# Semaphore ordering of the in-place Winograd weight sums on the Vector engine

A Trainium2 kernel in raw Bass, reviewed for correctness before it was run.

## The reference

~~~python
import numpy as np
import jax
import jax.numpy as jnp
def _softmax(x, axis=-1):
    return jax.nn.softmax(x, axis=axis)
def _gelu(x):
    return jax.nn.gelu(x, approximate=True)
def _silu(x):
    return jax.nn.silu(x)
def _sigmoid(x):
    return jax.nn.sigmoid(x)
def _layernorm(x, axis=-1, eps=1e-05):
    m = jnp.mean(x, axis=axis, keepdims=True)
    v = jnp.var(x, axis=axis, keepdims=True)
    return (x - m) / jnp.sqrt(v + eps)
def _scatter_add(tgt, idx, src, axis=0):
    return tgt.at[idx].add(src)
def _segment_sum(src, seg, n):
    return jax.ops.segment_sum(src, seg, n)
kernel_name = 'mk_xattn_ffn_d1_seqx_r4_d72389'
def setup_inputs(seed: int=0):
    np.random.seed(seed)
    _w = jnp.asarray
    def _rec_inputs():
        import jax
        import jax.numpy as jnp
        _rk = jax.random.key(seed)
        x = -0.0003929 + 0.9999 * jax.random.normal(jax.random.fold_in(_rk, 1), (16, 128, 1024), jnp.float32)
        _lenS = 128 - jax.random.randint(jax.random.fold_in(_rk, 7), (16,), 0, max(1, 128 // 4) + 1, jnp.int32)
        _lenS2 = 128 - jax.random.randint(jax.random.fold_in(_rk, 8), (16,), 0, max(1, 128 // 4) + 1, jnp.int32)
        _ctx_1024P = jax.random.normal(jax.random.fold_in(_rk, 11), (16, 16, 256), jnp.float32)
        _ctx_1024c = jax.random.dirichlet(jax.random.fold_in(_rk, 511), 0.3 * jnp.ones((16,), jnp.float32), (16, 128))
        _ctx_1024t = jnp.einsum('bsk,bkd->bsd', _ctx_1024c, _ctx_1024P)
        _ctx_1024t = _ctx_1024t * jax.lax.rsqrt(jnp.mean(jnp.square(_ctx_1024t)) + 1e-12) * 0.953939
        ctx_1024 = -1.39393e-06 + 0.999914 * (_ctx_1024t + 0.3 * jax.random.normal(jax.random.fold_in(_rk, 611), (16, 128, 256), jnp.float32))
        return (x, ctx_1024)
    x, ctx_1024 = _rec_inputs()
    def _L0_xattn_setup():
        import jax, jax.numpy as jnp
        import numpy as np
        import math
        DIM_V = 128
        key = jax.random.key(seed)
        k1, k2, k3, k4, k5, k6 = jax.random.split(key, 6)
        B, C, N, M = (8, DIM_V, 1024, 256)
        pcd_up = jax.random.normal(k1, (B, C, N), dtype=jnp.float32)
        pcd_down = jax.random.normal(k2, (B, C, M), dtype=jnp.float32)
        s = 1.0 / math.sqrt(C)
        Wq = jax.random.normal(k3, (C, C), dtype=jnp.float32) * s
        Wk = jax.random.normal(k4, (C, C), dtype=jnp.float32) * s
        Wv = jax.random.normal(k5, (C, C), dtype=jnp.float32) * s
        Wskip = jax.random.normal(k6, (C, C), dtype=jnp.float32) * s
        return {'pcd_up': pcd_up, 'pcd_down': pcd_down, 'Wq': Wq, 'Wk': Wk, 'Wv': Wv, 'Wskip': Wskip}
    _L0_xattn_all = _L0_xattn_setup()
    _L0_xattn_in = {k: v for k, v in _L0_xattn_all.items() if k in ('Wq', 'Wk', 'Wv', 'Wskip')}
    del _L0_xattn_all
    def _L0_ffn_setup():
        import jax, jax.numpy as jnp
        import numpy as np
        GROUP = 64
        def dequantize(W_q, scale, zero):
            out, half = W_q.shape
            hi = W_q >> 4 & 15
            lo = W_q & 15
            w = jnp.stack([hi, lo], axis=-1).reshape(out, half * 2).astype(scale.dtype)
            w = w.reshape(out, -1, GROUP)
            w = (w - zero[:, :, None]) * scale[:, :, None]
            return w.reshape(out, half * 2)
        key = jax.random.key(seed)
        ks = jax.random.split(key, 10)
        hidden, inter = (1024, 2752)
        B, S = (4, 256)
        x = jax.random.normal(ks[0], (B, S, hidden), dtype=jnp.float32)
        gate_Wq = jax.random.randint(ks[1], (inter, hidden // 2), 0, 64, dtype=jnp.int32)
        up_Wq = jax.random.randint(ks[2], (inter, hidden // 2), 0, 64, dtype=jnp.int32)
        down_Wq = jax.random.randint(ks[3], (hidden, inter // 2), 0, 64, dtype=jnp.int32)
        gate_scale = jax.random.uniform(ks[4], (inter, hidden // GROUP)) * 0.01 + 0.0001
        gate_zero = jax.random.uniform(ks[5], (inter, hidden // GROUP)) * 15.0
        up_scale = jax.random.uniform(ks[6], (inter, hidden // GROUP)) * 0.01 + 0.0001
        up_zero = jax.random.uniform(ks[7], (inter, hidden // GROUP)) * 15.0
        down_scale = jax.random.uniform(ks[8], (hidden, inter // GROUP)) * 0.01 + 0.0001
        down_zero = jax.random.uniform(ks[9], (hidden, inter // GROUP)) * 15.0
        return {'x': x, 'gate_Wq': gate_Wq, 'up_Wq': up_Wq, 'down_Wq': down_Wq, 'gate_scale': gate_scale, 'gate_zero': gate_zero, 'up_scale': up_scale, 'up_zero': up_zero, 'down_scale': down_scale, 'down_zero': down_zero}
    _L0_ffn_all = _L0_ffn_setup()
    _L0_ffn_in = {k: v for k, v in _L0_ffn_all.items() if k in ('gate_Wq', 'up_Wq', 'down_Wq', 'gate_scale', 'gate_zero', 'up_scale', 'up_zero', 'down_scale', 'down_zero')}
    del _L0_ffn_all
    return {'x': x, 'ctx_1024': ctx_1024, 'L0_xattn_Wq': _L0_xattn_in['Wq'], 'L0_xattn_Wk': _L0_xattn_in['Wk'], 'L0_xattn_Wv': _L0_xattn_in['Wv'], 'L0_xattn_Wskip': _L0_xattn_in['Wskip'], 'L0_ffn_gate_Wq': _L0_ffn_in['gate_Wq'], 'L0_ffn_up_Wq': _L0_ffn_in['up_Wq'], 'L0_ffn_down_Wq': _L0_ffn_in['down_Wq'], 'L0_ffn_gate_scale': _L0_ffn_in['gate_scale'], 'L0_ffn_gate_zero': _L0_ffn_in['gate_zero'], 'L0_ffn_up_scale': _L0_ffn_in['up_scale'], 'L0_ffn_up_zero': _L0_ffn_in['up_zero'], 'L0_ffn_down_scale': _L0_ffn_in['down_scale'], 'L0_ffn_down_zero': _L0_ffn_in['down_zero']}
def reference(x, ctx_1024, L0_xattn_Wq, L0_xattn_Wk, L0_xattn_Wv, L0_xattn_Wskip, L0_ffn_gate_Wq, L0_ffn_up_Wq, L0_ffn_down_Wq, L0_ffn_gate_scale, L0_ffn_gate_zero, L0_ffn_up_scale, L0_ffn_up_zero, L0_ffn_down_scale, L0_ffn_down_zero):
    import jax
    import jax.numpy as jnp
    def _L0_xattn_ref(pcd_up, pcd_down, Wq, Wk, Wv, Wskip):
        import jax, jax.numpy as jnp
        import numpy as np
        import math
        DIM_V = 128
        q = jnp.einsum('oc,bcn->bon', Wq, pcd_up)
        k = jnp.einsum('oc,bcm->bom', Wk, pcd_down)
        v = jnp.einsum('oc,bcm->bom', Wv, pcd_down)
        C = q.shape[1]
        scale = jnp.sqrt(jnp.asarray(C, dtype=q.dtype))
        energy = jnp.einsum('bcn,bcm->bnm', q, k) / scale
        attention = jax.nn.softmax(energy, axis=-1)
        x = jnp.einsum('bnm,bcm->bcn', attention, v)
        skip = jnp.einsum('oc,bcn->bon', Wskip, pcd_up)
        return skip + x
    def _L0_ffn_ref(x, gate_Wq, up_Wq, down_Wq, gate_scale, gate_zero, up_scale, up_zero, down_scale, down_zero):
        import jax, jax.numpy as jnp
        import numpy as np
        GROUP = 64
        def dequantize(W_q, scale, zero):
            out, half = W_q.shape
            hi = W_q >> 4 & 15
            lo = W_q & 15
            w = jnp.stack([hi, lo], axis=-1).reshape(out, half * 2).astype(scale.dtype)
            w = w.reshape(out, -1, GROUP)
            w = (w - zero[:, :, None]) * scale[:, :, None]
            return w.reshape(out, half * 2)
        Wg = dequantize(gate_Wq, gate_scale, gate_zero)
        Wu = dequantize(up_Wq, up_scale, up_zero)
        Wd = dequantize(down_Wq, down_scale, down_zero)
        g = jnp.einsum('bsh,ih->bsi', x, Wg)
        u = jnp.einsum('bsh,ih->bsi', x, Wu)
        h = jax.nn.silu(g) * u
        return jnp.einsum('bsi,hi->bsh', h, Wd)
    x = x + _L0_xattn_ref(_layernorm(x, axis=-1), ctx_1024, L0_xattn_Wq, L0_xattn_Wk, L0_xattn_Wv, L0_xattn_Wskip)
    x = x + _L0_ffn_ref(_layernorm(x, axis=-1), L0_ffn_gate_Wq, L0_ffn_up_Wq, L0_ffn_down_Wq, L0_ffn_gate_scale, L0_ffn_gate_zero, L0_ffn_up_scale, L0_ffn_up_zero, L0_ffn_down_scale, L0_ffn_down_zero)
    return x
_drawn_inputs = setup_inputs
def setup_inputs(seed=0):
    import zlib
    import numpy as np
    out = dict(_drawn_inputs(seed))
    spreads = {}
    factors = {}
    for name, (base, spread) in spreads.items():
        noise = np.random.default_rng([zlib.crc32(name.encode()), seed]).standard_normal(out[name].shape)
        drawn = base * np.exp(spread * noise) if base else spread * noise
        out[name] = jnp.asarray(drawn.astype(out[name].dtype))
    for name, factor in factors.items():
        out[name] = (out[name] * factor).astype(out[name].dtype)
    return out
~~~

## The kernel before

This version failed with a data race:

~~~text
RaceCondition: Single-core race (core 0)
WRITE(raw) without proper synchronization with prior op READ(raw) which is DVE instruction #390, but this WRITE is only synchronized with DVE instructions through #385.
Prior Instruction I-5905 : DVE TensorTensor wait:S[s_weight_hi]>=6 out=[dt.float16@w_gu1_set+4096:[[7168, 128], [1, 1024]]] in=[dt.float32@raw_set:[[1024, 128], [1, 1024]], dt.float16@w_gu1_set+512:[[7168, 128], [1, 1024]]] op=AluOpType.subtract  update:S[s_weight_lo]++1
Current Instruction I-5906 : DVE TensorTensor out=[dt.float32@raw_set+512:[[1024, 128], [1, 512]]] in=[dt.float32@quant_set+512:[[1024, 128], [1, 512]], dt.float32@raw_set+512:[[1024, 128], [1, 512]]] op=AluOpType.add  update:S[s_comb]++1
~~~

Parts that the change does not touch are left out, as marked.

~~~python
from contextlib import ExitStack
import numpy as np
import concourse.bass as bass
from concourse import mybir
F32 = mybir.dt.float32
F16 = mybir.dt.float16
BF16 = mybir.dt.bfloat16
I32 = mybir.dt.int32
ALU = mybir.AluOpType
ACT = mybir.ActivationFunctionType
X_AXIS = mybir.AxisListType.X
P = 128
B, C, N = 16, 128, 1024
M = 256
INTER = 2752
GROUP = 64
EPS = 1e-5
NT = N // P
NTH = NT // 2
H = N // 2
TOK = B * C
J = N // 256
PAIRS = INTER // 256
HALF = P // 2
WARM_UP = 10
EARLY = 1
JW = 1024
QG = P // (GROUP // 2)
NOUT = 512
W11, W12, W22, S2, S3, S4, S1 = range(7)
X11, X21, X22, T1, T2, T3, T4 = range(7)
NOP = 7
GROUPS = 2
QUADS = 4
GT = TOK // GROUPS
XROWS = 5
STAGES = 4
# ... lines 38 to 46 left out
STEPS = B + 1
LATE = [(6, T3), (6, T4), (7, X21), (7, X22), (7, T1), (7, T2), (7, T3), (7, T4)]
UNITS = [u for i in range(STEPS) for u in units_of_step(i)] + LATE
NTH_UNIT = {u: n for n, u in enumerate(UNITS)}
UNITS_BEFORE = [sum(len(units_of_step(j)) for j in range(i)) for i in range(STEPS + 1)]
def build(nc, x, ctx_in, att_weights, packed, grids, scales, zeros, out):
    ctx = ExitStack()
    with ctx:
        def sb(name, shape, dt):
            return ctx.enter_context(nc.sbuf_tensor(name, shape, dt))
        def sem(name):
            return ctx.enter_context(nc.semaphore(name))
# ... lines 59 to 102 left out
        ps = ctx.enter_context(nc.psum_tensor("ps", [P, 8, 512], F32))
# ... lines 104 to 146 left out
        s_weight = sem("s_weight")
        s_comb = sem("s_comb")
        s_weight_hi = sem("s_weight_hi")
        s_weight_lo = sem("s_weight_lo")
        s_p1 = sem("s_p1")
        s_p6 = sem("s_p6")
# ... lines 153 to 185 left out
        def _(sp):
# ... lines 187 to 206 left out
            def load_raw(job, done):
                wait(sp, s_weight_lo, done)
                sp.dma_start(raw[:, :], packed[job, :, :]).then_inc(s_raw_in, 16)
            def load_raw_d(job, done):
                wait(sp, s_weight_lo, done)
                sp.dma_start(raw_d[:, :], packed[job, :, :]).then_inc(s_raw_d_in, 16)
            load_batch(0)
# ... lines 214 to 305 left out
        def _(pe):
# ... lines 307 to 411 left out
            def product(e, g, w, xb, bank, fresh):
# ... lines 413 to 419 left out
                return mm
            def instance(n, idx, lo, after, block_ready):
                e, g = idx // 2, idx % 2
                a, b, c = (ps[:, 3 * (idx % 2) + k, :] for k in range(3))
                if g == 0:
                    pe.wait_ge(s_weight_lo, lo + 1)
                wait(pe, s_silu0, n - 1)
                block_ready(X11)
                product(e, g, W11, X11, a, True).then_inc(s_p1, 1)
                after(0)
                if g == 0:
                    pe.wait_ge(s_weight_lo, lo + 3)
                wait(pe, s_c21, n - 1)
                block_ready(T2)
# ... lines 434 to 443 left out
                if g == 0:
                    pe.wait_ge(s_weight_lo, lo + 4)
                wait(pe, s_c12, n - 1)
                block_ready(T1)
# ... lines 448 to 479 left out
            def first_tiles(p):
                def after(at):
                    if 1 <= at <= 5:
                        if at == 1:
                            pe.wait_ge(s_weight_lo, 10 * p + 10)
                        down_tile(p, 0, at - 1, six)
                return after
# ... lines 487 to 522 left out
            def y_block(g, th):
                at = 2 * g + th
                if at == 0:
                    pe.wait_ge(s_weight_lo, 10 * PAIRS + 6)
                bank = ps[:, at, :]
                if at == 0:
# ... lines 529 to 560 left out
            y_block(1, 0)
            pe.wait_ge(s_weight_lo, 10 * PAIRS + 8)
            for t in range(QUADS):
                last_down(0, t)
# ... lines 565 to 570 left out
        def _(act):
# ... lines 572 to 637 left out
            def plain_hi(weight, e):
# ... lines 639 to 641 left out
                act.copy(w_hi(e, W12, 2), r).then_inc(s_weight_hi, 1)
            def mixed_hi(comb, e):
                act.wait_ge(s_comb, comb + 3)
                act.copy(w_hi(e, S2, 2), q).then_inc(s_weight_hi, 1)
                act.wait_ge(s_comb, comb + 4)
                act.copy(w_hi(e, S4, 2), r).then_inc(s_weight_hi, 1)
            def down_hi(weight):
# ... lines 649 to 657 left out
            for i in range(1, STEPS):
                if i == 10:
                    step(i, lambda: plain_hi(0, 0))
                elif i == 14:
                    step(i, lambda: mixed_hi(0, 0))
                else:
                    step(i)
# ... lines 665 to 756 left out
                    if at == 5:
                        wait(act, s_down, 32 * p)
                        down_hi(6 * p + 4)
                return work
            def next_up(p):
                def work(at):
                    if at == 0:
                        act.wait_ge(s_p3, 4 * p + 2)
                        plain_hi(6 * p + 6, 0)
                    if at == 4:
                        mixed_hi(8 * p + 8, 0)
                return work
            act.wait_ge(s_store[4], 16 * len(range(4, B, XROWS)))
            instance(0, 0, 0, nothing, late_blocks, first_second_up)
            instance(1, 1, 0, end_of(0, 0, 0), last_block, second_up_and_down(0))
            instance(2, 2, 0, end_of(1, 1, 0), nothing, nothing)
            for n in range(XROWS):
                act.wait_ge(s_store[n], 16 * len(range(n, B, XROWS)))
            instance(3, 3, 0, end_of(2, 2, 0), first_tiles(0), next_up(0))
            def pair(p, body):
                done = 2 * B * (p - 1)
                instance(4 * p, 0, done + 8, end_of(4 * p - 1, 3, 0), middle_tiles(p - 1), second_up(p))
                instance(4 * p + 1, 1, done + 24, end_of(4 * p, 0, done + 16), last_tiles(p - 1),
                         second_up_and_down(p))
                if body:
                    instance(4 * p + 2, 2, done + 32, end_of(4 * p + 1, 1, done + 32), nothing, nothing)
                    instance(4 * p + 3, 3, 0, end_of(4 * p + 2, 2, 0), first_tiles(p), next_up(p))
            with nc.Fori(1, PAIRS, 1, engines=[act.engine], hint_back_edge=True) as p:
                pair(p, True)
            n0 = 4 * PAIRS
            all_tiles = 2 * B * PAIRS
            def y_weights(at):
                if at == 4:
                    act.wait_ge(s_p3, 4 * PAIRS)
                    for nib, src in enumerate((q, r)):
                        act.wait_ge(s_weight, 6 * PAIRS + 3 + nib)
                        act.copy(w_hi(1, nib, 1), src[:, 0:512]).then_inc(s_weight_hi, 1)
            def x_down_hi(at):
                if at == 5:
                    act.wait_ge(s_down, all_tiles)
                    act.wait_ge(s_weight, 6 * PAIRS + 5)
                    act.copy(w_d[:, 0, 0, :], q).then_inc(s_weight_hi, 1)
            instance(n0, 0, all_tiles - 24, end_of(n0 - 1, 3, 0), middle_tiles(PAIRS - 1), y_weights)
            instance(n0 + 1, 1, all_tiles - 8, end_of(n0, 0, all_tiles - 16), last_tiles(PAIRS - 1), x_down_hi)
            def y_silu(at):
                act.wait_ge(s_y, at + 1)
                if at < 2:
                    act.wait_ge(s_lo0, n0 + 1 + at)
                else:
                    act.wait_ge(s_ylo, at - 1)
                act.activation(act_h[0:HALF, at % 2, :], ps[0:HALF, at, :], ACT.Silu,
                               scale=pow2[0:HALF, 8:9]).then_inc(s_ysilu, 1)
            def y_hi(at):
                cols = slice(512 * at, 512 * at + 512)
                act.wait_ge(s_yh, at + 1)
                act.copy(h_hi[HALF:P, 1, cols], act_h[0:HALF, at % 2, :])
                act.copy(h_hi[0:HALF, 1, cols], act_h[0:HALF, at % 2, :]).then_inc(s_yhi, 1)
            silu1(n0 + 1, 1)
            y_silu(0)
            hi1(n0 + 1, 1, all_tiles)
            y_hi(0)
            act.wait_ge(s_weight, 6 * PAIRS + 6)
            act.copy(w_d[:, 0, 1, :], q).then_inc(s_weight_hi, 1)
            y_silu(1)
            y_hi(1)
            y_silu(2)
            d0 = B * PAIRS
            evict(d0, 0)
            y_hi(2)
            for t in range(1, 4):
                evict(d0 + t, t)
            y_silu(3)
            evict(d0 + 4, 4)
            y_hi(3)
            for t in range(5, B):
                evict(d0 + t, t)
        @block.vector
        def _(dve):
            def extremes():
                dve.wait_ge(s_grids_in, 96)
                for k in range(6):
                    last = dve.tensor_reduce(pow2[:, k:k + 1], grids_all[:, k, :], X_AXIS, ALU.max,
                                             apply_absolute_value=True)
                last.then_inc(s_extreme, 1)
            def after(ins):
                count[0] += 1
                ins.then_inc(s_pow2, 1)
                dve.wait_ge(s_pow2, count[0])
            count = [0]
            def powers_of_two():
                dve.wait_ge(s_extreme_all, 1)
                after(dve.tensor_tensor(pow2_tmp[:, 0:4:3], pow2_tmp[:, 0:4:3], pow2_tmp[:, 1:5:3], ALU.max))
                after(dve.tensor_scalar(pow2_tmp[:, 3:6:2], pow2_tmp[:, 3:6:2], 15.0, None, ALU.add))
                after(dve.tensor_tensor(pow2_tmp[:, 0:3:2], pow2_tmp[:, 0:3:2], pow2_tmp[:, 3:6:2], ALU.mult))
                after(dve.tensor_scalar(pow2_tmp[:, 6:8], pow2_tmp[:, 0:3:2], 2.0 ** -60, None, ALU.max))
                bits = pow2_tmp[:, 6:8].bitcast(I32)
                after(dve.tensor_scalar(bits, bits, 0x7F800000, None, ALU.bitwise_and))
                after(dve.reciprocal(pow2[:, 6:8], pow2_tmp[:, 6:8]))
                after(dve.tensor_scalar(pow2[:, 9:10], pow2[:, 6:7], 2.0 ** -19, None, ALU.mult))
                after(dve.tensor_scalar(pow2[:, 6:7], pow2[:, 6:7], 2.0 ** 12, None, ALU.mult))
                after(dve.tensor_scalar(pow2[:, 7:8], pow2[:, 7:8], 2.0 ** 14, None, ALU.mult))
                after(dve.tensor_scalar(pow2[:, 8:9], pow2_tmp[:, 6:7], 2.0 ** -12, None, ALU.mult))
                after(dve.tensor_tensor(pow2[:, 10:11], pow2_tmp[:, 6:7], pow2_tmp[:, 6:7], ALU.mult))
                after(dve.tensor_scalar(pow2[:, 10:11], pow2[:, 10:11], pow2_tmp[:, 7:8], 2.0 ** -7,
                                        ALU.mult, ALU.mult))
            def wait_carrier():
                dve.memset(carrier[:, :], 0.0)
            def row_stats(which, b):
                wait_carrier()
                for k in range(2):
                    st = dve.bn_stats(stats[:, which, k, :], row(b)[:, 512 * k:512 * k + 512])
                st.then_inc(s_stat[which], 1)
                dve.wait_ge(s_stat[which], b + 1)
                wait_carrier()
                dve.bn_aggr(mv[:, which, b % 2, :], stats[:, which, :, :].rearrange("p a b -> p (a b)")
                            ).then_inc(s_mv[which], 1)
            def normalize(which, b):
                dst, done = ((xn, s_xn), (xn2, s_xn2))[which]
                dve.wait_ge(s_rstd[which], b + 1)
                if which == 1 and b >= 2:
                    dve.wait_ge(s_mixed, 4 * (b // 2))
                dve.tensor_scalar(dst[:, b % 2, :], row(b), mv[:, which, b % 2, 0:1], rstd[:, which, b % 2:b % 2 + 1],
                                  ALU.subtract, ALU.mult).then_inc(done, 1)
            def x_arrived(i):
                dve.wait_ge(s_x_in[i % 2], 16 * (i // 2) + 16)
            def maxima(b, f):
                dve.wait_ge(s_energy, 2 * b + f + 1)
                dve.tensor_reduce(neg_max[:, f, :], ps_e[f], X_AXIS, ALU.max, negate=True).then_inc(s_max, 1)
            def block_lo(unit):
                k, u = unit
                dve.wait_ge(s_xt_hi, NTH_UNIT[unit] + 1)
                dve.tensor_tensor(xt[:, u, 1, :, P * k:P * k + P], ps_m.rearrange("p (j r) -> p j r", j=J),
                                  xt[:, u, 0, :, P * k:P * k + P], ALU.subtract).then_inc(s_xt_lo, 1)
            def add_attention(b, f):
                part = row(b)[:, H * f:H * f + H]
                dve.tensor_tensor(part, ps_o, part, ALU.add).then_inc(s_res, 1)
            def inverse_total(b, f):
                dve.wait_ge(s_exp, 2 * b + f + 1)
                dve.reciprocal(inv_total[:, f, :], total[:, f, :]).then_inc(s_inv, 1)
            def step(i, meanwhile=None):
                a, v, r0, kv = stages(i)
                units = units_of_step(i)
                slots = [None] * (4 - len(units)) + units if i % 2 else units + [None] * (4 - len(units))
                if i % 2 == 0 and len(units) == 1:
                    slots = [None, None, units[0], None]
                if a:
                    maxima(i, 0)
                if slots[0]:
                    block_lo(slots[0])
                if r0:
                    normalize(1, i - 2)
                if slots[1]:
                    block_lo(slots[1])
                if kv and i != 0:
                    x_arrived(i + 1)
                    row_stats(0, i + 1)
                if v:
                    dve.wait_ge(s_att, 2 * (i - 1) + 1)
                    add_attention(i - 1, 0)
                if slots[2]:
                    block_lo(slots[2])
                if a:
                    inverse_total(i, 0)
                    maxima(i, 1)
                if slots[3]:
                    block_lo(slots[3])
                if meanwhile:
                    meanwhile()
                if v:
                    dve.wait_ge(s_att, 2 * (i - 1) + 2)
                if kv and i != 0:
                    normalize(0, i + 1)
                if v:
                    add_attention(i - 1, 1)
                    dve.wait_ge(s_res, 2 * (i - 1) + 2)
                    row_stats(1, i - 1)
                if a:
                    inverse_total(i, 1)
            q_int, r_int, d_int = quant[:, :], raw[:, :], raw_d[:, :]
            q, r, rd = (t.bitcast(F32) for t in (q_int, r_int, d_int))
            q0, q1, r0_, r1 = q[:, 0:512], q[:, 512:1024], r[:, 0:512], r[:, 512:1024]
            def w_half(e, wp, first, n):
                return w_gu[e][:, wp, first:first + n, :].rearrange("p o n -> p (o n)")
            def nibbles(src, nibble):
                dve.tensor_scalar(q_int, src, 4, 15, ALU.logical_shift_right, ALU.bitwise_and).then_inc(s_nibble, 1)
                dve.tensor_scalar(src, src, 15, None, ALU.bitwise_and).then_inc(s_nibble, 1)
            def minus_zero(t_int, n, cols=slice(0, JW)):
                dve.wait_ge(s_nibble, n)
                dve.tensor_tensor(t_int.bitcast(F32)[:, cols], t_int[:, cols], grid[:, 1, cols],
                                  ALU.subtract).then_inc(s_minus_zero, 1)
            def times_scale(t, n, power, cols=slice(0, JW)):
                dve.wait_ge(s_minus_zero, n)
                dve.scalar_tensor_tensor(out=t[:, cols], in0=t[:, cols], scalar=pow2[:, power:power + 1],
                                         in1=grid[:, 0, cols], op0=ALU.mult, op1=ALU.mult).then_inc(s_weight, 1)
            def lo_of(dst, src, hi, n):
                dve.wait_ge(s_weight_hi, n)
                dve.tensor_tensor(dst, src, hi, ALU.subtract).then_inc(s_weight_lo, 1)
            def plain_lo(e, hi):
                lo_of(w_half(e, 1, W11, 1), q0, w_half(e, 0, W11, 1), hi + 1)
                lo_of(w_half(e, 1, W12, 2), r, w_half(e, 0, W12, 2), hi + 2)
            def first_sums():
                dve.tensor_tensor(r1, q1, r1, ALU.add).then_inc(s_comb, 1)
                dve.tensor_tensor(q1, q0, q1, ALU.subtract).then_inc(s_comb, 1)
            def second_sums(comb):
                dve.wait_ge(s_comb, comb + 1)
                dve.tensor_tensor(q0, r1, q0, ALU.subtract).then_inc(s_comb, 1)
                dve.wait_ge(s_comb, comb + 3)
                dve.tensor_tensor(r0_, r0_, q0, ALU.subtract).then_inc(s_comb, 1)
            def mixed_lo(e, hi):
                lo_of(w_half(e, 1, S2, 2), q, w_half(e, 0, S2, 2), hi + 3)
                lo_of(w_half(e, 1, S4, 2), r, w_half(e, 0, S4, 2), hi + 4)
            for b in range(2):
                x_arrived(b)
                row_stats(0, b)
                normalize(0, b)
            def first_raw():
                dve.wait_ge(s_raw_in, 16)
                nibbles(r_int, 0)
            def first_minus(nib):
                dve.wait_ge(s_grid_in, 16 * QG)
                minus_zero((q_int, r_int)[nib], nib + 1)
            first_job = {
                2: powers_of_two,
                4: first_raw,
                5: lambda: first_minus(0),
                6: lambda: first_minus(1),
                7: lambda: times_scale(q, 1, 6),
                8: lambda: times_scale(r, 2, 6),
                11: lambda: plain_lo(0, 0),
                12: first_sums,
                13: lambda: second_sums(0),
                14: lambda: mixed_lo(0, 0),
            }
            step(0)
            extremes()
            for i in range(1, STEPS):
                step(i, first_job.get(i))
            def bank(idx, k):
                return ps[:, 3 * (idx % 2) + k, :]
            def u1_out(n, idx):
                dve.wait_ge(s_p6, n + 1)
                dve.wait_ge(s_m1, n + 1)
                dve.tensor_tensor(u1[:, idx % 2, :], bank(idx, 1), m1s[:, idx % 2, :], ALU.add).then_inc(s_u1, 1)
            def u2_out(n, idx):
                dve.wait_ge(s_p7, n + 1)
                dve.tensor_tensor(u2[:, idx % 2, :], bank(idx, 1), m1s[:, idx % 2, :], ALU.add).then_inc(s_u2, 1)
            def c22_out(n, idx):
                dve.wait_ge(s_p5, n + 1)
                dve.wait_ge(s_u2, n + 1)
                dve.tensor_tensor(u2[:, idx % 2, :], bank(idx, 2), u2[:, idx % 2, :], ALU.add).then_inc(s_c22, 1)
            def c21_out(n, idx):
                dve.wait_ge(s_p4, n + 1)
                dve.tensor_tensor(m1s[:, idx % 2, :], bank(idx, 1), m1s[:, idx % 2, :], ALU.add).then_inc(s_c21, 1)
            def c12_out(n, idx):
                dve.wait_ge(s_p3, n + 1)
                dve.tensor_tensor(u1[:, idx % 2, :], bank(idx, 2), u1[:, idx % 2, :], ALU.add).then_inc(s_c12, 1)
            def h0_out(n, idx):
                a = act_h[:, idx % 2, :]
                dve.wait_ge(s_c21, n + 1)
                dve.wait_ge(s_silu0, n + 1)
                dve.scalar_tensor_tensor(out=a, in0=m1s[:, idx % 2, :], scalar=pow2[:, 9:10], in1=a,
                                         op0=ALU.mult, op1=ALU.mult).then_inc(s_h0, 1)
            def h1_out(n, idx):
                a = u1[:, idx % 2, :]
                dve.wait_ge(s_silu1, n + 1)
                dve.scalar_tensor_tensor(out=a, in0=u2[:, idx % 2, :], scalar=pow2[:, 9:10], in1=a,
                                         op0=ALU.mult, op1=ALU.mult).then_inc(s_h1, 1)
            def lo0(n, idx):
                e, g = idx // 2, idx % 2
                cols = slice(GT * g, GT * g + 512)
                dve.wait_ge(s_hi0, n + 1)
                dve.tensor_tensor(h_lo[:, e, cols], act_h[:, idx % 2, :], h_hi[:, e, cols], ALU.subtract
                                  ).then_inc(s_lo0, 1)
            def lo1(n, idx):
                e, g = idx // 2, idx % 2
                cols = slice(GT * g + 512, GT * g + 1024)
                dve.wait_ge(s_hi1, n + 1)
                dve.tensor_tensor(h_lo[:, e, cols], u1[:, idx % 2, :], h_hi[:, e, cols], ALU.subtract
                                  ).then_inc(s_lo1, 1)
            def instance(n, idx, before, work):
                work(0)
                before(0)
                u1_out(n, idx)
                before(1)
                work(1)
                u2_out(n, idx)
                work(2)
                c22_out(n, idx)
                work(3)
                c21_out(n, idx)
                h0_out(n, idx)
                work(4)
                c12_out(n, idx)
                lo0(n, idx)
                work(5)
            def nothing(at):
                pass
            def end_of(n, idx):
                def before(at):
                    if at == 0:
                        h1_out(n, idx)
                    else:
                        lo1(n, idx)
                return before
            def second_up(p):
                def work(at):
                    if at == 1:
                        dve.wait_ge(s_raw_in, 32 * p + 32)
                        nibbles(r_int, 6 * p + 2)
                    if at == 2:
                        dve.wait_ge(s_grid_in, 16 * QG * (3 * p + 2))
                        minus_zero(q_int, 6 * p + 3)
                        minus_zero(r_int, 6 * p + 4)
                    if at == 3:
                        times_scale(q, 6 * p + 3, 6)
                        times_scale(r, 6 * p + 4, 6)
                    if at == 5:
                        plain_lo(1, 10 * p + 4)
                return work
            def second_up_and_down(p):
                def work(at):
                    if at == 0:
                        first_sums()
                        second_sums(8 * p + 4)
                    if at == 1:
                        mixed_lo(1, 10 * p + 4)
                    if at == 2:
                        dve.wait_ge(s_raw_d_in, 16 * p + 16)
                        nibbles(d_int, 6 * p + 4)
                    if at == 3:
                        dve.wait_ge(s_grid_in, 16 * QG * (3 * p + 3))
                        minus_zero(q_int, 6 * p + 5)
                        minus_zero(d_int, 6 * p + 6)
                    if at == 4:
                        times_scale(q, 6 * p + 5, 7)
                    if at == 5:
                        times_scale(rd, 6 * p + 6, 7)
                return work
            def down_and_next_up(p):
                def work(at):
                    if at == 1:
                        for nib, src in enumerate((q, rd)):
                            lo_of(w_d[:, 1, nib, :], src, w_d[:, 0, nib, :], 10 * p + 9 + nib)
                    if at == 2:
                        dve.wait_ge(s_raw_in, 32 * p + 48)
                        nibbles(r_int, 6 * p + 6)
                    if at == 3:
                        dve.wait_ge(s_grid_in, 16 * QG * (3 * p + 4))
                        minus_zero(q_int, 6 * p + 7)
                        minus_zero(r_int, 6 * p + 8)
                    if at == 4:
                        times_scale(q, 6 * p + 7, 6)
                    if at == 5:
                        times_scale(r, 6 * p + 8, 6)
                return work
            def next_up(p):
                def work(at):
                    if at == 1:
                        plain_lo(0, 10 * p + 10)
                    if at == 2:
                        first_sums()
                    if at == 3:
                        second_sums(8 * p + 8)
                    if at == 5:
                        mixed_lo(0, 10 * p + 10)
                return work
            def first_instance(at):
                block_lo(LATE[at + (at > 1)])
                if at == 1:
                    block_lo(LATE[2])
                second_up(0)(at)
                if at == 4:
                    dve.wait_ge(s_mixed, 4 * (B // 2))
            def second_instance(at):
                second_up_and_down(0)(at)
                if at == 0:
                    block_lo(LATE[7])
            normalize(1, B - 1)
            instance(0, 0, nothing, first_instance)
            instance(1, 1, end_of(0, 0), second_instance)
            instance(2, 2, end_of(1, 1), down_and_next_up(0))
            instance(3, 3, end_of(2, 2), next_up(0))
            with nc.Fori(1, PAIRS, 1, engines=[dve.engine], hint_back_edge=True) as p:
                instance(4 * p, 0, end_of(4 * p - 1, 3), second_up(p))
                instance(4 * p + 1, 1, end_of(4 * p, 0), second_up_and_down(p))
                instance(4 * p + 2, 2, end_of(4 * p + 1, 1), down_and_next_up(p))
                instance(4 * p + 3, 3, end_of(4 * p + 2, 2), next_up(p))
            n0 = 4 * PAIRS
            def y_weights(at):
                if at == 1:
                    dve.wait_ge(s_raw_in, 32 * PAIRS + 32)
                    nibbles(r_int, 6 * PAIRS + 2)
                if at == 2:
                    dve.wait_ge(s_grid_in, 16 * QG * (3 * PAIRS + 2))
                    minus_zero(q_int, 6 * PAIRS + 3, slice(0, 512))
                    minus_zero(r_int, 6 * PAIRS + 4, slice(0, 512))
                if at == 3:
                    times_scale(q, 6 * PAIRS + 3, 6, slice(0, 512))
                    times_scale(r, 6 * PAIRS + 4, 6, slice(0, 512))
                if at == 5:
                    lo_of(w_half(1, 1, W11, 1), q0, w_half(1, 0, W11, 1), 10 * PAIRS + 5)
                    lo_of(w_half(1, 1, W12, 1), r0_, w_half(1, 0, W12, 1), 10 * PAIRS + 6)
            def last_nibbles(y):
                dve.wait_ge(s_raw_d_in, 16 * (PAIRS + 1 + y))
                size = P // 4 if y else P // 2
                for lo in range(0, P, 2 * size):
                    dve.tensor_scalar(q_int[lo:lo + size, :], d_int[lo:lo + size, :], 4, 15,
                                      ALU.logical_shift_right, ALU.bitwise_and)
                    nibble = dve.tensor_scalar(q_int[lo + size:lo + 2 * size, :],
                                               d_int[lo + size:lo + 2 * size, :], 15, None, ALU.bitwise_and)
                nibble.then_inc(s_nibble, 1)
            def last_weights(y):
                dve.wait_ge(s_grid_in, 16 * QG * (3 * PAIRS + 3 + y))
                minus_zero(q_int, 6 * PAIRS + 5 + y)
                times_scale(q, 6 * PAIRS + 5 + y, 7)
            def last_lo(y):
                dve.wait_ge(s_weight_hi, 10 * PAIRS + 7 + y)
                rows = slice(HALF, P) if y else slice(0, P)
                lo = w_d[rows, 0, 1, :] if y else w_d[rows, 1, 0, :]
                dve.tensor_tensor(lo, q[rows, :], w_d[rows, 0, y, :], ALU.subtract).then_inc(s_weight_lo, 1)
            def x_down(at):
                if at == 2:
                    last_nibbles(0)
                if at == 3:
                    last_weights(0)
            def y_h(at):
                a = act_h[0:HALF, at % 2, :]
                dve.wait_ge(s_ysilu, at + 1)
                dve.scalar_tensor_tensor(out=a, in0=ps[HALF:P, at, :], scalar=pow2[HALF:P, 9:10], in1=a,
                                         op0=ALU.mult, op1=ALU.mult).then_inc(s_yh, 1)
            def y_lo(at):
                cols = slice(512 * at, 512 * at + 512)
                dve.wait_ge(s_yhi, at + 1)
                dve.tensor_tensor(h_lo[0:HALF, 1, cols], act_h[0:HALF, at % 2, :], h_hi[0:HALF, 1, cols],
                                  ALU.subtract).then_inc(s_ylo, 1)
            instance(n0, 0, end_of(n0 - 1, 3), y_weights)
            instance(n0 + 1, 1, end_of(n0, 0), x_down)
            last_lo(0)
            h1_out(n0 + 1, 1)
            dve.wait_ge(s_down, 2 * B * PAIRS)
            dve.memset(h_all[HALF:P, 3072:4096], 0.0)
            last_nibbles(1)
            y_h(0)
            lo1(n0 + 1, 1)
            last_weights(1)
            y_lo(0)
            last_lo(1)
            for at in range(1, 4):
                y_h(at)
                y_lo(at)
def kernel(x, ctx_1024, L0_xattn_Wq, L0_xattn_Wk, L0_xattn_Wv, L0_xattn_Wskip, L0_ffn_gate_Wq, L0_ffn_up_Wq,
           L0_ffn_down_Wq, L0_ffn_gate_scale, L0_ffn_gate_zero, L0_ffn_up_scale, L0_ffn_up_zero,
           L0_ffn_down_scale, L0_ffn_down_zero):
    import concourse.bacc as bacc
    from concourse.bass_utils import run_bass_kernel_spmd
    cut = PAIRS * 256
    cut_y = cut + P
    def gate_up_layout(gate, up, rows):
        a = np.stack([np.asarray(gate), np.asarray(up)])
        a = a.reshape(2, INTER, J, rows)
        full = a[:, :cut].reshape(2, PAIRS, P, 2, J, rows).transpose(1, 3, 5, 0, 4, 2)
        tile_x = a[:, cut:cut_y].reshape(2, P // 2, 2, J, rows).transpose(4, 0, 3, 2, 1)
        tile_y = a[:, cut_y:].reshape(2, P // 4, 2, J, rows).transpose(4, 3, 0, 2, 1).reshape(rows, 1, J, P)
        tile_y = np.concatenate([tile_y, np.zeros_like(tile_y)], axis=1)
        return full.reshape(PAIRS, 2, rows, JW), tile_x.reshape(1, rows, JW), tile_y.reshape(1, rows, JW)
    def down_layout(a, rows):
        a = np.asarray(a).T
        x0, y0 = PAIRS * rows, PAIRS * rows + rows // 2
        return a[:x0].reshape(PAIRS, 1, rows, N), np.tile(a[x0:y0], (2, 1))[None], np.tile(a[y0:], (4, 1))[None]
    def jobs(gate, up, down, rows):
        pairs_gu, x_gu, y_gu = gate_up_layout(gate, up, rows)
        pairs_d, x_d, y_d = down_layout(down, rows)
        pairs = np.concatenate([pairs_gu, pairs_d], axis=1).reshape(3 * PAIRS, rows, JW)
        return np.concatenate([pairs, x_gu, y_gu, x_d, y_d])
    packed = jobs(L0_ffn_gate_Wq, L0_ffn_up_Wq, L0_ffn_down_Wq, P)
    grids = np.stack([jobs(L0_ffn_gate_scale, L0_ffn_up_scale, L0_ffn_down_scale, QG),
                      jobs(L0_ffn_gate_zero, L0_ffn_up_zero, L0_ffn_down_zero, QG)], axis=2)
    arrays = {
        "x": np.asarray(x),
        "ctx": np.asarray(ctx_1024),
        "att_weights": np.stack([np.asarray(L0_xattn_Wq), np.asarray(L0_xattn_Wk), np.asarray(L0_xattn_Wv).T,
                                 np.asarray(L0_xattn_Wskip).T], axis=1),
        "packed": packed,
        "grids": grids,
        "scales": np.stack([np.asarray(a).reshape(P, -1) for a in
                            (L0_ffn_gate_scale, L0_ffn_up_scale, L0_ffn_down_scale)]),
        "zeros": np.stack([np.asarray(a).reshape(P, -1) for a in
                           (L0_ffn_gate_zero, L0_ffn_up_zero, L0_ffn_down_zero)]),
    }
    arrays = {k: np.ascontiguousarray(a) for k, a in arrays.items()}
    nc = bacc.Bacc("TRN2", target_bir_lowering=False, num_devices=1, dynamic_dma_scratch_size=4096)
    args = [nc.dram_tensor(k, a.shape, mybir.dt.from_np(a.dtype), kind="ExternalInput").ap()
            for k, a in arrays.items()]
    out = nc.dram_tensor("out", (B, C, N), F32, kind="ExternalOutput").ap()
    build(nc, *args, out)
    r = run_bass_kernel_spmd(nc, [arrays], core_ids=[0])
    return r.results[0]["out"]
~~~

## The change

The kernel forms the Winograd combinations S1 to S4 of the dequantised gate and up weights in place in `quant` and `raw`, on the Vector engine. The change makes `first_sums` wait until the low parts of the plain weights have been taken from `raw` and `quant` before overwriting any of it. It also orders the two sums of `first_sums`, and `second_sums` behind both, through `s_comb`. The three callers pass the counts that belong to their weight set.

~~~diff
--- before.py
+++ after.py
@@ -953,13 +953,15 @@
                 dve.tensor_tensor(dst, src, hi, ALU.subtract).then_inc(s_weight_lo, 1)
             def plain_lo(e, hi):
                 lo_of(w_half(e, 1, W11, 1), q0, w_half(e, 0, W11, 1), hi + 1)
                 lo_of(w_half(e, 1, W12, 2), r, w_half(e, 0, W12, 2), hi + 2)
-            def first_sums():
+            def first_sums(lo, comb):
+                dve.wait_ge(s_weight_lo, lo + 2)
                 dve.tensor_tensor(r1, q1, r1, ALU.add).then_inc(s_comb, 1)
+                dve.wait_ge(s_comb, comb + 1)
                 dve.tensor_tensor(q1, q0, q1, ALU.subtract).then_inc(s_comb, 1)
             def second_sums(comb):
-                dve.wait_ge(s_comb, comb + 1)
+                dve.wait_ge(s_comb, comb + 2)
                 dve.tensor_tensor(q0, r1, q0, ALU.subtract).then_inc(s_comb, 1)
                 dve.wait_ge(s_comb, comb + 3)
                 dve.tensor_tensor(r0_, r0_, q0, ALU.subtract).then_inc(s_comb, 1)
             def mixed_lo(e, hi):
@@ -982,9 +984,9 @@
                 6: lambda: first_minus(1),
                 7: lambda: times_scale(q, 1, 6),
                 8: lambda: times_scale(r, 2, 6),
                 11: lambda: plain_lo(0, 0),
-                12: first_sums,
+                12: lambda: first_sums(0, 0),
                 13: lambda: second_sums(0),
                 14: lambda: mixed_lo(0, 0),
             }
             step(0)
@@ -1075,9 +1077,9 @@
                 return work
             def second_up_and_down(p):
                 def work(at):
                     if at == 0:
-                        first_sums()
+                        first_sums(10 * p + 4, 8 * p + 4)
                         second_sums(8 * p + 4)
                     if at == 1:
                         mixed_lo(1, 10 * p + 4)
                     if at == 2:
@@ -1113,9 +1115,9 @@
                 def work(at):
                     if at == 1:
                         plain_lo(0, 10 * p + 10)
                     if at == 2:
-                        first_sums()
+                        first_sums(10 * p + 10, 8 * p + 8)
                     if at == 3:
                         second_sums(8 * p + 8)
                     if at == 5:
                         mixed_lo(0, 10 * p + 10)
~~~

## The check

The check is the build for the chip, then a run in the instruction-level simulator with its race detector on. The run must end, and the outputs must be finite and agree with the reference within bounds. The ways it can end:

A. it passes
B. a data race: two accesses to the same memory (SBUF, PSUM or DRAM) that nothing orders, a PSUM bank conflict among them
C. a semaphore race: a wait that different increments can meet, or an increment or clear that is not ordered with a wait and can change what the wait sees
D. deadlock or hang: instructions wait on each other for ever, whether the build finds the cycle, the simulator stops, or the run times out
E. NaN or inf turns up in an output or on the way
F. wrong values: finite, but they differ from the reference by more than the check allows
G. a read of memory that was never written or still holds another tile's data, or an access out of bounds
H. the build refuses the kernel: no space, an operand or instruction that the hardware rules do not allow, or a check of the builder such as low-precision accumulation
I. the chip stops the program with an error

## The review, before the run

**The reported race.** `plain_lo` reads all of `r`, and `first_sums` then writes only `r1`. In `second_up(0)` followed by `second_up_and_down(0)` the two are adjacent DVE instructions, at slot 5 of one instance and slot 0 of the next. The new `dve.wait_ge(s_weight_lo, lo + 2)` covers that read.

**Counts of `s_weight_lo`.** There are 10 per pair:
- set 0: 10p+1 to 10p+4
- set 1: 10p+5 to 10p+8
- down: 10p+9 and 10p+10

The calls wait for 2, 10p+6 and 10p+12. Each is exactly the second `lo_of` of the matching `plain_lo`, which DVE issued earlier, so the engine cannot block itself.

**Counts of `s_comb`.** There are 4 per set, with bases 0, 8p+4 and 8p+8. `first_sums` gives comb+1 and comb+2, and `second_sums` gives comb+3 and comb+4. ACT's waits in `mixed_hi` (comb+3 for `q`, comb+4 for `r`) still mean complete halves.

**In-place algebra.** r1=q1+r1 is S1, q1=q0−q1 is S3, q0=r1−q0 is S2, and r0=r0−q0 is S4. Each operand is read before it is replaced. The wait for comb+2 protects the q0 read of S3.

**The same kind of hazard elsewhere.** Within an instance, some slots are ordered by other work:
- `lo1` waits for ACT's `hi1`, which needs `h1_out`. This orders everything issued before `h1_out`.
- `c22_out` waits on `s_u2`, and `h0_out` on `s_c21`.

The unprotected crossings include slot 1→2, 4→5 and 5→next 0:
- `next_up` 1→2, `plain_lo` then `first_sums`: the new wait covers it.
- `second_up_and_down` 1→2, `mixed_lo` reads `q`, then `nibbles(d_int)` writes `q_int`: no semaphore between, but both use the whole tile with the same pattern.
- `down_and_next_up` 1→2, `lo_of` on `q`, then `nibbles(r_int)`: the same shape.
- 4→5: the `times_scale` calls touch different tiles.

The old run supports accepting equal patterns. The second op of `nibbles` overwrites `src` right after the first op read it, with no wait, and that passed. The old pair in `first_sums` over `q1` also passed at step 12. The reported pair had shifted patterns (1024 columns read, 512 written at +512). An int32 write after a float32 read of the same bytes has no earlier example, so it keeps some risk.

**Other readers of `q` and `r`.** ACT's reads are closed by `s_weight_hi` in each `lo_of`. DMA reloads of `raw` wait on `s_weight_lo`.

**Tail.**
- `last_nibbles(0)` writes partition slices after `lo_of(..., q0, ...)`. `lo1(n0, 0)` orders them.
- `last_nibbles(1)` writes 32-partition slices of `q_int` after `last_lo(0)` read all of `q`. The only wait in `last_nibbles(1)` is `s_raw_d_in >= 16*(PAIRS+2)`. `load_raw_d` gates on `s_weight_lo` by the count that it is passed. The call is not shown, so it is open whether that count covers `last_lo(0)`.
- The memset of `h_all` follows the wait for all down tiles of the full pairs.
- `last_lo(0)` follows ACT's wait for `s_down`.
- Nibble, minus-zero and weight counts run to 6·PAIRS+6 and agree.

**Build, deadlock, numerics.** The waits use the same kinds of expression of `p` as before, and no operand or shape changes. Only DVE self-waits were added. The arithmetic is unchanged, and P1 to P7 combine correctly into C11, C12, C21 and C22.

**Least trusted place.** The `quant` reuse in `nibbles` after `mixed_lo` or the down `lo_of`, then `last_nibbles(1)`. The loop and tail of ACT, PE and SP were not reached by the failed run and are partly unseen.

Chances: A 63%, B 23%, C 2%, D 4%, E 1%, F 4%, G 1%, H 1%, I 1%.

Forecast: A

## The result

The version failed with a data race.

~~~text
RaceCondition: Single-core race (core 0)
WRITE(quant) without proper synchronization with prior op READ(quant) which is DVE instruction #399, but this WRITE is only synchronized with DVE instructions through #397.
Prior Instruction I-5926 : DVE TensorTensor wait:S[s_weight_hi]>=7 out=[dt.float16@w_gu1_set+5120:[[7168, 128], [1, 1024]]] in=[dt.float32@quant_set:[[1024, 128], [1, 1024]], dt.float16@w_gu1_set+1536:[[7168, 128], [1, 1024]]] op=AluOpType.subtract  update:S[s_weight_lo]++1
Current Instruction I-5932 : DVE TensorScalarPtr wait:S[s_raw_d_in]>=16 out=[dt.int32@quant_set:[[1024, 128], [1, 1024]]] in=[dt.int32@raw_d_set:[[1024, 128], [1, 1024]], 4, 15] op0=AluOpType.logical_shift_right reverse0=False op1=AluOpType.bitwise_and reverse1=False apply_transpose=False is_tensor_scalar_addr=False is_scalar_tensor_tensor=False is_tensor_tensor_scan=False negate_second_output=False  update:S[s_nibble]++1
~~~

## The repair

A later version passed the same check. Against the failing version:

~~~diff
--- before.py
+++ after.py
@@ -931,19 +931,20 @@
                     dve.wait_ge(s_res, 2 * (i - 1) + 2)
                     row_stats(1, i - 1)
                 if a:
                     inverse_total(i, 1)
             q_int, r_int, d_int = quant[:, :], raw[:, :], raw_d[:, :]
             q, r, rd = (t.bitcast(F32) for t in (q_int, r_int, d_int))
             q0, q1, r0_, r1 = q[:, 0:512], q[:, 512:1024], r[:, 0:512], r[:, 512:1024]
             def w_half(e, wp, first, n):
                 return w_gu[e][:, wp, first:first + n, :].rearrange("p o n -> p (o n)")
-            def nibbles(src, nibble):
+            def nibbles(src, lo):
+                wait(dve, s_weight_lo, lo)
                 dve.tensor_scalar(q_int, src, 4, 15, ALU.logical_shift_right, ALU.bitwise_and).then_inc(s_nibble, 1)
                 dve.tensor_scalar(src, src, 15, None, ALU.bitwise_and).then_inc(s_nibble, 1)
             def minus_zero(t_int, n, cols=slice(0, JW)):
                 dve.wait_ge(s_nibble, n)
                 dve.tensor_tensor(t_int.bitcast(F32)[:, cols], t_int[:, cols], grid[:, 1, cols],
                                   ALU.subtract).then_inc(s_minus_zero, 1)
             def times_scale(t, n, power, cols=slice(0, JW)):
                 dve.wait_ge(s_minus_zero, n)
                 dve.scalar_tensor_tensor(out=t[:, cols], in0=t[:, cols], scalar=pow2[:, power:power + 1],
@@ -1058,19 +1059,19 @@
                     if at == 0:
                         h1_out(n, idx)
                     else:
                         lo1(n, idx)
                 return before
             def second_up(p):
                 def work(at):
                     if at == 1:
                         dve.wait_ge(s_raw_in, 32 * p + 32)
-                        nibbles(r_int, 6 * p + 2)
+                        nibbles(r_int, 10 * p + 4)
                     if at == 2:
                         dve.wait_ge(s_grid_in, 16 * QG * (3 * p + 2))
                         minus_zero(q_int, 6 * p + 3)
                         minus_zero(r_int, 6 * p + 4)
                     if at == 3:
                         times_scale(q, 6 * p + 3, 6)
                         times_scale(r, 6 * p + 4, 6)
                     if at == 5:
                         plain_lo(1, 10 * p + 4)
@@ -1078,36 +1079,36 @@
             def second_up_and_down(p):
                 def work(at):
                     if at == 0:
                         first_sums(10 * p + 4, 8 * p + 4)
                         second_sums(8 * p + 4)
                     if at == 1:
                         mixed_lo(1, 10 * p + 4)
                     if at == 2:
                         dve.wait_ge(s_raw_d_in, 16 * p + 16)
-                        nibbles(d_int, 6 * p + 4)
+                        nibbles(d_int, 10 * p + 8)
                     if at == 3:
                         dve.wait_ge(s_grid_in, 16 * QG * (3 * p + 3))
                         minus_zero(q_int, 6 * p + 5)
                         minus_zero(d_int, 6 * p + 6)
                     if at == 4:
                         times_scale(q, 6 * p + 5, 7)
                     if at == 5:
                         times_scale(rd, 6 * p + 6, 7)
                 return work
             def down_and_next_up(p):
                 def work(at):
                     if at == 1:
                         for nib, src in enumerate((q, rd)):
                             lo_of(w_d[:, 1, nib, :], src, w_d[:, 0, nib, :], 10 * p + 9 + nib)
                     if at == 2:
                         dve.wait_ge(s_raw_in, 32 * p + 48)
-                        nibbles(r_int, 6 * p + 6)
+                        nibbles(r_int, 10 * p + 10)
                     if at == 3:
                         dve.wait_ge(s_grid_in, 16 * QG * (3 * p + 4))
                         minus_zero(q_int, 6 * p + 7)
                         minus_zero(r_int, 6 * p + 8)
                     if at == 4:
                         times_scale(q, 6 * p + 7, 6)
                     if at == 5:
                         times_scale(r, 6 * p + 8, 6)
                 return work
@@ -1141,30 +1142,31 @@
             with nc.Fori(1, PAIRS, 1, engines=[dve.engine], hint_back_edge=True) as p:
                 instance(4 * p, 0, end_of(4 * p - 1, 3), second_up(p))
                 instance(4 * p + 1, 1, end_of(4 * p, 0), second_up_and_down(p))
                 instance(4 * p + 2, 2, end_of(4 * p + 1, 1), down_and_next_up(p))
                 instance(4 * p + 3, 3, end_of(4 * p + 2, 2), next_up(p))
             n0 = 4 * PAIRS
             def y_weights(at):
                 if at == 1:
                     dve.wait_ge(s_raw_in, 32 * PAIRS + 32)
-                    nibbles(r_int, 6 * PAIRS + 2)
+                    nibbles(r_int, 10 * PAIRS + 4)
                 if at == 2:
                     dve.wait_ge(s_grid_in, 16 * QG * (3 * PAIRS + 2))
                     minus_zero(q_int, 6 * PAIRS + 3, slice(0, 512))
                     minus_zero(r_int, 6 * PAIRS + 4, slice(0, 512))
                 if at == 3:
                     times_scale(q, 6 * PAIRS + 3, 6, slice(0, 512))
                     times_scale(r, 6 * PAIRS + 4, 6, slice(0, 512))
                 if at == 5:
                     lo_of(w_half(1, 1, W11, 1), q0, w_half(1, 0, W11, 1), 10 * PAIRS + 5)
                     lo_of(w_half(1, 1, W12, 1), r0_, w_half(1, 0, W12, 1), 10 * PAIRS + 6)
             def last_nibbles(y):
+                dve.wait_ge(s_weight_lo, 10 * PAIRS + 6 + y)
                 dve.wait_ge(s_raw_d_in, 16 * (PAIRS + 1 + y))
                 size = P // 4 if y else P // 2
                 for lo in range(0, P, 2 * size):
                     dve.tensor_scalar(q_int[lo:lo + size, :], d_int[lo:lo + size, :], 4, 15,
                                       ALU.logical_shift_right, ALU.bitwise_and)
                     nibble = dve.tensor_scalar(q_int[lo + size:lo + 2 * size, :],
                                                d_int[lo + size:lo + 2 * size, :], 15, None, ALU.bitwise_and)
                 nibble.then_inc(s_nibble, 1)
             def last_weights(y):
~~~

## Which parts matter

Each of these was run through the same check:

- the repair without its part at lines 1067 to 1067 (from `nibbles(r_int, 6 * p + 2)`) of the failing version: passed the check
- the repair without its part at lines 1150 to 1150 (from `nibbles(r_int, 6 * PAIRS + 2)`) of the failing version: passed the check
- only the part of the repair at lines 940 to 940 (from `def nibbles(src, nibble):`) of the failing version: failed with a data race, as before
- only the part of the repair at lines 1067 to 1067 (from `nibbles(r_int, 6 * p + 2)`) of the failing version: failed with a data race, as before
- only the part of the repair at lines 1087 to 1087 (from `nibbles(d_int, 6 * p + 4)`) of the failing version: failed with a data race, as before
- only the part of the repair at lines 1104 to 1104 (from `nibbles(r_int, 6 * p + 6)`) of the failing version: failed with a data race, as before

## Why

**The fault.** In `second_up_and_down(p)`, slot 1 runs `mixed_lo(1, 10 * p + 4)`. Its first `lo_of` reads all of `q`. Slot 2 runs `nibbles(d_int, 6 * p + 4)`, whose first instruction writes all of `q_int`. Both are views of `quant`. Between them DVE waits only for `s_weight_hi` in the second `lo_of`, for `s_p7` in `u2_out` and for `s_raw_d_in`. None of these covers completion of the read of `q`. The second argument of `nibbles` is named `nibble`, and the body never uses it.

**Matching the message.** The prior read waits for `s_weight_hi>=7`. That is `hi + 3` with hi = 4, so p = 0 in `second_instance`. The current write waits for `s_raw_d_in>=16`, which is `16 * p + 16` with p = 0.

The DVE numbers can be counted. The earlier message gives #390 to the second read of `plain_lo`. After it come four sums (#391 to #394), `block_lo(LATE[7])` (#395), `h1_out` (#396), `u1_out` (#397), `lo1` (#398) and the first `lo_of` of `mixed_lo` (#399). This takes waits as uncounted, and it lands exactly on the reported number. Then follow the second `lo_of` (#400), `u2_out` (#401) and the write (#402).

So ordering reaches only `u1_out`. That fits `u2_out` waiting on `s_p7` from a PE that had waited for `u1_out`, but the PE lines are left out. The changed `first_sums` got past its own race. This is the next unguarded reuse.

**The repair.** `nibbles` gains `wait(dve, s_weight_lo, lo)`, and this caller passes `10 * p + 8`. That is the count after the second `lo_of` of `mixed_lo`. DVE now writes `quant` only once both reads have completed. This is real ordering and not just silence. DVE issued those increments earlier, so the wait cannot block it.

In the runs of parts neither of these two lines passes alone:
- With line 940 alone the caller still passes `6 * p + 4`, which is 4 at p = 0. `first_sums` had already waited for 6, so the new wait orders nothing.
- With line 1087 alone the right count goes into an unused argument.

Line 1104 alone also fails as before. It passes a count to an unused argument and concerns a later place. That place has the same shape: `lo_of` on `q` and `rd`, then `nibbles(r_int, ...)`. By reading, the write of `q_int` needs at least 10p+9, the count after the `lo_of` on `q`; the repair passes 10p+10. No run shows the repair without this line.

The repair passes with line 1067 left out and with line 1150 left out; leaving out both at once was not run. In `y_weights`, and in `second_up(p)` from p = 1 on, `lo1` stands between the last reads of `q` and the write. It waits for `s_hi1`, which by the visible pattern follows `h1_out` through ACT. At p = 0 the first instance has `nothing` in that place; there, by reading, the attention steps after `mixed_lo(0, 0)` wait for `s_res` from later DVE instructions.

**Not settled.**
- Whether the new wait in `last_nibbles` is needed (not run).
- Whether lines 940, 1087 and 1104 alone would pass (not run).
- Why the race detector accepts the second instruction of `nibbles` overwriting `src` right after the first read it. That stays unguarded in the passing version. The accepted pair is adjacent and of one dtype. The rejected pair has two instructions between and a float32 read against an int32 write.

## On a chip

Nothing shown proves harm on a chip. The Trainium skill's page "VectorE: DVE Perf Modes" reports stale data for a read after a write between consecutive DVE instructions without a semaphore, removed by one intervening instruction. Here it is a write after a read with two instructions between, so the evidence is only the checker's objection.

## The review in hindsight

The review found the exact pair and still forecast A. It wrote "`mixed_lo` reads `q`, then `nibbles(d_int)` writes `q_int`: no semaphore between, but both use the whole tile with the same pattern."

The wrong step was "The old run supports accepting equal patterns." Both precedents, inside `nibbles` and inside the old `first_sums`, were adjacent instructions of one dtype. The rejected pair has the second `lo_of` and `u2_out` in between and changes from float32 to int32. The review noted the dtype, but it did not count the instructions between. Two accepted cases were stretched into a rule that no run had tested.

The code offered two signs. `nibbles(src, nibble)` takes a count and never uses it. And the previous failure already named a DVE read followed by a DVE write with nothing waiting for `s_weight_lo`, which is the same relation two slots earlier.

The review said that `lo1` orders everything issued before `h1_out`. By that rule the crossings in `y_weights`, and in `second_up(p)` from p = 1 on, are ordered, and the runs without line 1067 and without line 1150 agree with it. It was also right to call the `quant` reuse in `nibbles` the least trusted place.

## What to carry to other kernels

When a race repair adds a wait at one reuse of a buffer, list every other instruction that overwrites that buffer and find the wait that covers every reader before it, on the same engine too. An accepted overlap between adjacent instructions does not show that the checker accepts it with others in between or with another dtype. Check that a count passed to a helper is used in a wait, and that its value reaches the increment of the reader to be covered: here the wait alone and the count alone both still failed with a data race.
